# A change to a kernel

A Trainium2 kernel in Tile for eight cores. Each change is traced through the code before it is run; then its result is given, and at the end why.

## The reference

~~~python
import numpy as np
import jax
import jax.numpy as jnp
def _softmax(x, axis=-1):
    return jax.nn.softmax(x, axis=axis)
def _gelu(x):
    return jax.nn.gelu(x, approximate=True)
def _silu(x):
    return jax.nn.silu(x)
def _sigmoid(x):
    return jax.nn.sigmoid(x)
def _layernorm(x, axis=-1, eps=1e-05):
    m = jnp.mean(x, axis=axis, keepdims=True)
    v = jnp.var(x, axis=axis, keepdims=True)
    return (x - m) / jnp.sqrt(v + eps)
def _scatter_add(tgt, idx, src, axis=0):
    return tgt.at[idx].add(src)
def _segment_sum(src, seg, n):
    return jax.ops.segment_sum(src, seg, n)
kernel_name = 'mk_adaln_d1_jaxref_r4_23281b'
def setup_float32(seed: int=0):
    np.random.seed(seed)
    _w = jnp.asarray
    def _L0_attn_setup():
        import jax, jax.numpy as jnp
        import numpy as np
        B, T, C = (64, 64, 256)
        N_HEAD, HEAD_SIZE, KV_RANK = (16, 64, 128)
        BLOCK_SIZE = 64
        key = jax.random.key(0)
        ks = jax.random.split(key, 5)
        HD = N_HEAD * HEAD_SIZE
        def init(k, shape):
            fan_in = shape[0]
            bound = 1.0 / np.sqrt(fan_in)
            return jax.random.uniform(k, shape, jnp.float32, -bound, bound)
        return {'x': jax.random.normal(ks[0], (B, T, C), jnp.float32), 'w_kv_down': init(ks[1], (C, KV_RANK)), 'w_kv_up': init(ks[2], (KV_RANK, 2 * HD)), 'w_q': init(ks[3], (C, HD)), 'w_out': init(ks[4], (HD, C))}
    _L0_attn_in = _L0_attn_setup()
    def _L0_ffn_setup():
        import jax, jax.numpy as jnp
        import numpy as np
        E, K, D, F = (8, 2, 256, 1024)
        EPS = 1e-06
        B, S = (2, 256)
        key = jax.random.key(0)
        ks = jax.random.split(key, 6)
        s_in = 1.0 / np.sqrt(D)
        s_mid = 1.0 / np.sqrt(F)
        return {'x': jax.random.normal(ks[0], (B, S, D), dtype=jnp.float32), 'Wg': jax.random.normal(ks[1], (D, E), dtype=jnp.float32) * s_in, 'gamma': jnp.ones((E, D), dtype=jnp.float32), 'beta': jnp.zeros((E, D), dtype=jnp.float32), 'W1': jax.random.normal(ks[2], (E, D, F), dtype=jnp.float32) * s_in, 'b1': jnp.zeros((E, F), dtype=jnp.float32), 'W2': jax.random.normal(ks[3], (E, F, D), dtype=jnp.float32) * s_mid, 'b2': jnp.zeros((E, D), dtype=jnp.float32)}
    _L0_ffn_in = _L0_ffn_setup()
    _L0_c = _w((lambda *s: np.random.randn(*s).astype(np.float32) * 0.05)(4, 256))
    _L0_wmod = _w((lambda *s: np.random.randn(*s).astype(np.float32) * 0.05)(256, 6 * 256) * 256 ** (-0.5))
    _d = {'L0_attn_x': _L0_attn_in['x'], 'L0_attn_w_kv_down': _L0_attn_in['w_kv_down'], 'L0_attn_w_kv_up': _L0_attn_in['w_kv_up'], 'L0_attn_w_q': _L0_attn_in['w_q'], 'L0_attn_w_out': _L0_attn_in['w_out'], 'L0_ffn_Wg': _L0_ffn_in['Wg'], 'L0_ffn_gamma': _L0_ffn_in['gamma'], 'L0_ffn_beta': _L0_ffn_in['beta'], 'L0_ffn_W1': _L0_ffn_in['W1'], 'L0_ffn_b1': _L0_ffn_in['b1'], 'L0_ffn_W2': _L0_ffn_in['W2'], 'L0_ffn_b2': _L0_ffn_in['b2'], 'L0_c': _L0_c, 'L0_wmod': _L0_wmod}
    _x0 = _d['L0_attn_x']
    _d['L0_attn_x'] = jax.random.normal(jax.random.fold_in(jax.random.key(0), 1), (4, 1024, 256), dtype=_x0.dtype)
    del _x0
    return _d
def reference_float32(L0_attn_x, L0_attn_w_kv_down, L0_attn_w_kv_up, L0_attn_w_q, L0_attn_w_out, L0_ffn_Wg, L0_ffn_gamma, L0_ffn_beta, L0_ffn_W1, L0_ffn_b1, L0_ffn_W2, L0_ffn_b2, L0_c, L0_wmod):
    def _L0_attn_ref(x, w_kv_down, w_kv_up, w_q, w_out):
        import jax, jax.numpy as jnp
        import numpy as np
        B, T, C = (64, 64, 256)
        N_HEAD, HEAD_SIZE, KV_RANK = (16, 64, 128)
        BLOCK_SIZE = 64
        Bx, Tx, Cx = x.shape
        HD = N_HEAD * HEAD_SIZE
        latent_kv = x @ w_kv_down
        kv = latent_kv @ w_kv_up
        k, v = (kv[..., :HD], kv[..., HD:])
        k = k.reshape(Bx, Tx, N_HEAD, HEAD_SIZE)
        v = v.reshape(Bx, Tx, N_HEAD, HEAD_SIZE)
        q = (x @ w_q).reshape(Bx, Tx, N_HEAD, HEAD_SIZE)
        scale = HEAD_SIZE ** (-0.5)
        att = jnp.einsum('bqhd,bkhd->bhqk', q, k) * scale
        causal = jnp.tril(jnp.ones((Tx, Tx), dtype=bool))
        att = jnp.where(causal, att, -jnp.inf)
        att = jax.nn.softmax(att, axis=-1)
        y = jnp.einsum('bhqk,bkhd->bqhd', att, v)
        y = y.reshape(Bx, Tx, HD)
        return y @ w_out
    def _L0_ffn_ref(x, Wg, gamma, beta, W1, b1, W2, b2):
        import jax, jax.numpy as jnp
        import numpy as np
        E, K, D, F = (8, 2, 256, 1024)
        EPS = 1e-06
        B, S = (2, 256)
        orig_shape = x.shape
        xf = x.reshape(-1, orig_shape[-1])
        scores = xf @ Wg
        w, idx = jax.lax.top_k(scores, K)
        w = jax.nn.softmax(w, axis=-1)
        mu = jnp.mean(xf, axis=-1, keepdims=True)
        var = jnp.var(xf, axis=-1, keepdims=True)
        xhat = (xf - mu) * jax.lax.rsqrt(var + EPS)
        normed = xhat[None, :, :] * gamma[:, None, :] + beta[:, None, :]
        h = jax.nn.relu(jnp.einsum('end,edf->enf', normed, W1) + b1[:, None, :])
        out = jnp.einsum('enf,efd->end', h, W2) + b2[:, None, :] + xf[None, :, :]
        cw = jnp.sum(w[..., None] * jax.nn.one_hot(idx, E, dtype=w.dtype), axis=1)
        y = jnp.einsum('ne,end->nd', cw, out)
        return y.reshape(orig_shape)
    x = L0_attn_x
    mod = (_silu(L0_c) @ L0_wmod).reshape(L0_c.shape[0], 6, 1, -1)
    sa, ca, ga, sb, cb, gb = (mod[:, 0], mod[:, 1], mod[:, 2], mod[:, 3], mod[:, 4], mod[:, 5])
    ga = (2 * (ga >= 0) - 1) * jnp.maximum(jnp.abs(ga), 0.25)
    gb = (2 * (gb >= 0) - 1) * jnp.maximum(jnp.abs(gb), 0.25)
    h = _layernorm(x, axis=-1) * (1 + ca) + sa
    x = x + ga * _L0_attn_ref(h, L0_attn_w_kv_down, L0_attn_w_kv_up, L0_attn_w_q, L0_attn_w_out)
    h = _layernorm(x, axis=-1) * (1 + cb) + sb
    x = x + gb * _L0_ffn_ref(h, L0_ffn_Wg, L0_ffn_gamma, L0_ffn_beta, L0_ffn_W1, L0_ffn_b1, L0_ffn_W2, L0_ffn_b2)
    return x
_drawn_inputs = setup_float32
def setup_float32(seed=0):
    import zlib
    import numpy as np
    out = dict(_drawn_inputs(seed))
    spreads = {'L0_ffn_gamma': (1.0, 0.6),
     'L0_ffn_beta': (0.0, 2.0),
     'L0_ffn_b1': (0.0, 2.0),
     'L0_ffn_b2': (0.0, 2.0)}
    factors = {'L0_attn_w_kv_down': 8.0,
     'L0_attn_w_kv_up': 8.0,
     'L0_attn_w_q': 8.0,
     'L0_attn_w_out': 8.0,
     'L0_ffn_Wg': 6.883,
     'L0_ffn_W1': 8.0,
     'L0_ffn_W2': 6.395}
    for name, (base, spread) in spreads.items():
        noise = np.random.default_rng([zlib.crc32(name.encode()), seed]).standard_normal(out[name].shape)
        drawn = base * np.exp(spread * noise) if base else spread * noise
        out[name] = jnp.asarray(drawn.astype(out[name].dtype))
    for name, factor in factors.items():
        out[name] = (out[name] * factor).astype(out[name].dtype)
    return out
def setup_inputs():
    return {k: jnp.asarray(v).astype(jnp.bfloat16) for k, v in setup_float32(0).items()}
def reference(**inputs):
    out = reference_float32(**{k: v.astype(jnp.float32) for k, v in inputs.items()})
    return jax.tree.map(lambda v: v.astype(jnp.bfloat16), out)
~~~

## The kernel

This version passes the check below. Parts that the changes do not touch are left out, as marked.

~~~python
from contextlib import ExitStack
import numpy as np
import concourse.bass as bass
import concourse.tile as tile
from concourse import mybir
F32 = mybir.dt.float32
F16 = mybir.dt.float16
BF = mybir.dt.bfloat16
U32 = mybir.dt.uint32
AF = mybir.ActivationFunctionType
ALU = mybir.AluOpType
AXX = mybir.AxisListType.X
P = 128
C = 112
def input_shard_spec():
    return {
        "L0_attn_x": (("core_a", "core_b"), None, None),
        "L0_c": (("core_a", "core_b"), None),
    }
def kernel(tc, ins, outs):
    nc = tc.nc
    x = ins["L0_attn_x"]
# ... lines 23 to 31 left out
    patk_d = nc.inline_tensor(np.tile(pat[:, 0:P], (1, 32)), name="patk_d")
    patq_d = nc.inline_tensor(np.tile(pat[:, P:2 * P], (1, 8)), name="patq_d")
# ... lines 34 to 37 left out
    with es:
        sb = es.enter_context(tc.sbuf_pool(name="const", bufs=1))
        ps = es.enter_context(tc.psum_pool(name="ps", bufs=1))
        def psS(name, dt=F32):
            return ps.tile([P, 512] if dt == F32 else [P, 1024], dt, name=name, tag="S", bufs=3)
        def psT(name):
            return ps.tile([P, 512], F32, name=name, tag="T", bufs=2)
        def psY(name, dt=F32):
            return ps.tile([P, 512] if dt == F32 else [P, 1024], dt, name=name, tag="Y", bufs=1)
        def psF(name, dt=F32):
            return ps.tile([P, 512] if dt == F32 else [P, 1024], dt, name=name, tag="F", bufs=2)
# ... lines 49 to 52 left out
        xs_t = [fr.tile([P, 2, 256], BF, name=f"xs{i}") for i in range(4)]
        wmod = fr.tile([P, 2, 1536], BF, name="wmod")
        wq = fr.tile([P, 2, 1024], BF, name="wq")
        wup = fr.tile([P, 2048], BF, name="wup")
        wdn = fr.tile([P, 2, 128], BF, name="wdn")
        vec = sb.tile([P, P], BF, name="vec")
        idf = sb.tile([P, P], F32, name="idf")
        flag = sb.tile([P, 1], F32, name="flag")
        cT = sb.tile([P, 2], BF, name="cT")
        wo = sb.tile([P, 8, 256], BF, name="wo")
        wg = sb.tile([P, 2, 8], BF, name="wg")
        b2 = sb.tile([8, 256], BF, name="b2")
        xo = sb.tile([P, 4, 256], BF, name="xo")
        tri = sb.tile([P, P], F16, name="tri")
        nc.scalar.dma_start(out=cT[:], in_=ins["L0_c"].rearrange("o (k p) -> p (o k)", p=P))
        nc.sync.dma_start(out=xs_t[0][0:1, 0, :], in_=x[0, 0:1, :])
        nc.sync.dma_start(out=xs_t[0][1:128, 0, :], in_=x[0, bass.ds(par, 127), :])
        nc.sync.dma_start(out=xs_t[0][:, 1, :], in_=x[0, bass.ds(par + 127, 128), :])
        nc.gpsimd.dma_start(out=idf[:], in_=ident_d[:, :])
        nc.scalar.dma_start(out=wmod[:, :, 0:512], in_=ins["L0_wmod"][:, 0:512].rearrange("(k p) f -> p k f", p=P))
        nc.scalar.dma_start(out=wdn[:], in_=ins["L0_attn_w_kv_down"].rearrange("(k p) f -> p k f", p=P))
        nc.scalar.dma_start(out=wup[:, 0:1024], in_=ins["L0_attn_w_kv_up"][:, 0:1024])
        nc.sync.dma_start(out=wq[:], in_=ins["L0_attn_w_q"].rearrange("(k p) f -> p k f", p=P))
        nc.sync.dma_start(out=xs_t[1][:], in_=x[0, bass.ds(par + 255, 256), :].rearrange("(k p) c -> p k c", p=P))
        nc.sync.dma_start(out=flag[:], in_=flag_d[bass.ds(pid, 1), :].rearrange("o p -> p o"))
        for i in range(2, 4):
            nc.sync.dma_start(out=xs_t[i][:], in_=x[0, bass.ds(par + (256 * i - 1), 256), :].rearrange("(k p) c -> p k c", p=P))
        nc.sync.dma_start(out=wup[:, 1024:2048], in_=ins["L0_attn_w_kv_up"][:, 1024:2048])
        def late_loads():
            for t_ in (wmod[0:1, 0, 512:513], wo[0:1, 0, 0:1], xo[0:1, 0, 0:1]):
                nc.gpsimd.tensor_copy(t_, QPs[0][0:1, 14, 0:1])
            nc.sync.dma_start(out=vec[2:18, :], in_=ins["L0_ffn_gamma"].rearrange("e (k p) -> (e k) p", p=P))
            nc.sync.dma_start(out=vec[18:34, :], in_=ins["L0_ffn_beta"].rearrange("e (k p) -> (e k) p", p=P))
            nc.sync.dma_start(out=vec[34:98, :], in_=ins["L0_ffn_b1"].rearrange("e (k p) -> (e k) p", p=P))
            nc.sync.dma_start(out=wmod[:, :, 512:1536], in_=ins["L0_wmod"][:, 512:1536].rearrange("(k p) f -> p k f", p=P))
            nc.sync.dma_start(out=wo[:], in_=ins["L0_attn_w_out"].rearrange("(k p) f -> p k f", p=P))
            nc.sync.dma_start(
                out=xo[:],
                in_=x[0].rearrange("(i r two) c -> r i two c", two=2, r=P)[:, :, bass.ds(par, 1), :].rearrange("r i o c -> r i (o c)"),
            )
            nc.sync.dma_start(out=tri[:], in_=tri_d[:, :])
            nc.sync.dma_start(out=wg[:], in_=ins["L0_ffn_Wg"].rearrange("(k p) f -> p k f", p=P))
            nc.sync.dma_start(out=b2[:], in_=ins["L0_ffn_b2"][:, :])
        wsrc = fr.tile([P, 512], F16, name="wsrc")
        nc.vector.memset(wsrc[:], 0.0)
        nc.vector.memset(vec[0:2, :], 0.0)
        tbl = fr.tile([P, 1], F32, name="tbl")
        nc.vector.memset(tbl[:], 0.0)
        nc.scalar.activation(tbl[:], tbl[:], AF.Exp)
        idh = sb.tile([P, P], F16, name="idh")
        idb = sb.tile([P, P], BF, name="idb")
        ones = sb.tile([P, P], F16, name="ones")
# ... lines 105 to 107 left out
        mhalf = sb.tile([P, 4], F32, name="mhalf")
        nc.gpsimd.memset(mhalf[:], -0.5)
        neg = sb.tile([P, 512], BF, name="neg")
        nc.gpsimd.memset(neg[:], 0.0)
        nc.gpsimd.affine_select(out=neg[:, 256:512], in_=neg[:, 256:512], pattern=[[-1, 256]], compare_op=ALU.is_ge,
                                fill=-1e30, base=1, channel_multiplier=2)
        iot = sb.tile([P, 8], F32, name="iot")
        nc.gpsimd.iota(iot[:], pattern=[[1, 8]], base=0, channel_multiplier=0, allow_small_or_imprecise_dtypes=True)
        iotC = sb.tile([P, C], F16, name="iotC")
        nc.gpsimd.iota(iotC[:], pattern=[[1, C]], base=-1024, channel_multiplier=0, allow_small_or_imprecise_dtypes=True)
        iotX = sb.tile([P, 256 - C], F16, name="iotX")
        nc.gpsimd.iota(iotX[:], pattern=[[1, 256 - C]], base=C - 1024, channel_multiplier=0, allow_small_or_imprecise_dtypes=True)
        Pt = at.tile([P, 4, 1024], BF, name="Pt")
        nc.gpsimd.memset(Pt[:, :, 0:64], 0.0)
        def rstd(dst, var, eps):
            nc.vector.tensor_scalar(out=dst, in0=var, scalar1=eps, scalar2=None, op0=ALU.add)
            nc.gpsimd.tensor_tensor(out=dst, in0=dst, in1=mhalf[:, 0:dst.shape[-1]], op=ALU.pow)
        def warm(n, name="warm"):
            w = psT(name)
            for _ in range(n):
                nc.tensor.matmul(w[:], wsrc[:, 0:128], wsrc[:], start=True, stop=True)
        warm(14)
        vT = sb.tile([P, 98], F32, name="vT")
        def vec_cols():
            pv = psF("pv", BF)
            nc.tensor.transpose(pv[:, 0:98], vec[0:98, :], idb[0:98, 0:98])
            nc.vector.tensor_copy(vT[:], pv[:, 0:98])
        sc = sb.tile([P, 2], F32, name="sc")
# ... lines 136 to 138 left out
        scb = sb.tile([P, 2], F16, name="scb")
# ... lines 140 to 144 left out
        modc = sb.tile([P, 4], F32, name="modc")
        nc.vector.tensor_copy(modc[:, 0:2], pm[:, 0:2])
        nc.vector.tensor_scalar(out=modc[:, 2:4], in0=pm[:, 2:4], scalar1=1.0, scalar2=None, op0=ALU.add)
        modr = sb.tile([P, 4, 256], F32, name="modr")
        ga, sbm, cbm, gb = (modr[:, j, :] for j in range(4))
        b2g = sb.tile([8, 256], F16, name="b2g")
        scr = sb.tile([P, 2, P], F16, name="scr")
        def mod_row(j):
            def f():
                s0 = (512, 768, 1024, 1280)[j]
                if j == 0:
                    for k in range(2):
                        nc.gpsimd.tensor_copy(scr[:, k, :], scb[:, k:k + 1].to_broadcast([P, P]))
                pr = psF("pr")
                for k in range(2):
                    nc.tensor.matmul(pr[:, 0:256], scr[:, k, :], wmod[:, k, s0:s0 + 256], start=(k == 0), stop=(k == 1))
                if j in (0, 3):
                    sg = at.tile([P, 256], F32, name="sg")
                    nc.vector.tensor_scalar(out=sg[:], in0=pr[:, 0:256], scalar1=0.0, scalar2=2.0, op0=ALU.is_ge, op1=ALU.mult)
                    nc.scalar.activation(modr[:, j, :], pr[:, 0:256], AF.Abs)
                    nc.gpsimd.tensor_scalar(out=modr[:, j, :], in0=modr[:, j, :], scalar1=0.25, scalar2=None, op0=ALU.max)
                    nc.vector.scalar_tensor_tensor(out=modr[:, j, :], in0=sg[:], scalar=-1.0, in1=modr[:, j, :], op0=ALU.add, op1=ALU.mult)
                elif j == 2:
                    nc.vector.tensor_scalar(out=modr[:, j, :], in0=pr[:, 0:256], scalar1=1.0, scalar2=None, op0=ALU.add)
                else:
                    nc.scalar.copy(modr[:, j, :], pr[:, 0:256])
                if j == 3:
                    nc.gpsimd.tensor_tensor(out=b2g[:], in0=b2[:], in1=modr[0:8, 3, :], op=ALU.mult)
            return f
        KP = fr.tile([P, 8, 1024], F16, name="KP")
        ka = at.tile([P, 16, 1024], F16, name="ka")
        V = at.tile([P, 8, 16, 65], F16, name="V")
        nc.gpsimd.memset(V[:, 1:8, :, 64:65], 1.0)
        qab = [at.tile([P, 2, 8, P], F16, name=f"qa{n}") for n in range(4)]
        def fillq(n):
            nc.sync.dma_start(out=qab[n][64:128, 1, :, :].rearrange("p h t -> p (h t)"), in_=patq_d[:, :])
            (nc.vector if n < 2 else nc.gpsimd).memset(qab[n][64:128, 0, :, :], 0.0)
        def fillk(i):
            nc.sync.dma_start(out=ka[64:128, :, 256 * i:256 * i + 256], in_=patk_d[:, :].rearrange("p (h t) -> p h t", h=16))
        QPs, qas, ysbs = {}, {}, {}
        QPz = [at.tile([P, 16, P], F16, name=f"QPz{n}") for n in range(2)]
        nc.vector.memset(QPz[0][:], 0.0)
        nc.gpsimd.memset(QPz[1][:], 0.0)
        def front(i):
            xs = xs_t[i]
            xn = fr.tile([P, 2, 256], F16, name="xn", bufs=2)
            hT = fr.tile([P, 2, 256], F16, name="hT", bufs=2)
            lat = fr.tile([P, 256], F16, name="lat", bufs=2)
            QP = QPz[i % 2]
            QPs[i] = QP
            for hf in range(2):
                qas[i, hf] = qab[(2 * i + hf) % 4]
            rs = fr.tile([P, 2], F32, name="rs", bufs=4)
            mv = fr.tile([P, 2, 2], F32, name="mv", bufs=4)
            def f0a():
                st = fr.tile([P, 2, 6], F32, name="st", bufs=2)
                for k in range(2):
                    nc.vector.bn_stats(st[:, k, :], xs[:, k, :])
                    nc.vector.bn_aggr(mv[:, k, :], st[:, k, :])
                rstd(rs[:], mv[:, :, 1], 1e-5)
            def f0b():
                for k in range(2):
                    nc.vector.tensor_scalar(out=xn[:, k, :], in0=xs[:, k, :], scalar1=mv[:, k, 0:1], scalar2=rs[:, k:k + 1],
                                            op0=ALU.subtract, op1=ALU.mult)
            def f1():
                pt = psF("pt", F16)
                for c in range(2):
                    for k in range(2):
                        nc.tensor.transpose(pt[:, 256 * c + 128 * k:256 * c + 128 * k + 128], xn[:, k, 128 * c:128 * c + 128], idh[:])
                if i == 0:
                    nc.vector.tensor_scalar(out=hT[:, 0, :], in0=pt[:, 0:256], scalar1=modc[:, 2:3], scalar2=modc[:, 0:1], op0=ALU.mult, op1=ALU.add)
                else:
                    nc.scalar.activation(hT[:, 0, :], pt[:, 0:256], AF.Identity, bias=modc[:, 0:1], scale=modc[:, 2:3])
                nc.scalar.activation(hT[:, 1, :], pt[:, 256:512], AF.Identity, bias=modc[:, 1:2], scale=modc[:, 3:4])
            def f2():
                pl = psF("pl")
                for c in range(2):
                    nc.tensor.matmul(pl[:, 0:256], wdn[:, c, :], hT[:, c, :], start=(c == 0), stop=(c == 1))
                nc.scalar.copy(lat[:], pl[:, 0:256])
            def fq(g):
                def f():
                    hTo = [hT[:, c, :].rearrange("p (n two) -> p n two", two=2)[:, :, 1] for c in range(2)]
                    pq = psF("pq")
                    for hq in range(4):
                        hp = 4 * g + hq
                        for c in range(2):
                            nc.tensor.matmul(pq[:, 128 * hq:128 * hq + 128], wq[:, c, 128 * hp:128 * hp + 128], hTo[c], start=(c == 0), stop=(c == 1))
                    for s in range(2):
                        dst = QP[64 * s:64 * s + 64, 8 * g + s:8 * g + 8:2, :]
                        src = pq[64 * s:64 * s + 64, :].rearrange("p (h q) -> p h q", q=P)
                        if i == 0 and s == 1:
                            nc.vector.tensor_scalar(out=dst, in0=src, scalar1=0.125, scalar2=None, op0=ALU.mult)
                        else:
                            nc.scalar.mul(dst, src, 0.125)
                return f
            def qdma(hf):
                def f():
                    for s in range(2):
                        for v in range(2):
                            nc.sync.dma_start(out=qas[i, hf][0:64, v, s::2, :], in_=QP[64 * s:64 * s + 64, 8 * hf + s:8 * hf + 8:2, :])
                return f
            def fk(g):
                def f():
                    pk = psF("pk")
                    for hq in range(2):
                        hp = 2 * g + hq
                        nc.tensor.matmul(pk[:, 256 * hq:256 * hq + 256], wup[:, 128 * hp:128 * hp + 128], lat[:], start=True, stop=True)
                    cpy = nc.vector.tensor_copy if (i == 0 and g % 2 == 0) else nc.scalar.copy
                    cpy(KP[:, 2 * g:2 * g + 2, 256 * i:256 * i + 256], pk[:].rearrange("p (h t) -> p h t", h=2))
                    if g % 2 == 1:
                        for s in range(2):
                            nc.sync.dma_start(out=ka[0:64, 4 * (g - 1) + s:4 * g + 4:2, 256 * i:256 * i + 256],
                                              in_=KP[64 * s:64 * s + 64, 2 * g - 2:2 * g + 2, 256 * i:256 * i + 256])
                return f
            def fv(k, n):
                def f():
                    kb = 2 * i + k
                    pvv = psF("pvv")
                    nc.tensor.matmul(pvv[:], lat[:, 128 * k:128 * k + 128], wup[:, 1024 + 512 * n:1536 + 512 * n], start=True, stop=True)
                    src = pvv[:].rearrange("p (h d) -> p h d", d=64)
                    if kb == 0:
                        nc.scalar.activation(V[:, kb, 8 * n:8 * n + 8, 0:64], src, AF.Copy, scale=flag[:, 0:1])
                        if n == 0:
                            nc.vector.tensor_scalar(out=V[:, 0, :, 64], in0=ones[:, 0:16], scalar1=flag[:, 0:1], scalar2=None, op0=ALU.mult)
                    else:
                        nc.scalar.copy(V[:, kb, 8 * n:8 * n + 8, 0:64], src)
# ... lines 271 to 274 left out
        def maxp(i, hf):
            n = 256 * (i + 1)
            st = {}
            def alloc():
                if "mg" not in st:
                    st["mg"] = at.tile([P, 8], F32, name="mg", bufs=3)
                    st["ma"] = at.tile([P, 8], F32, name="ma", bufs=3)
                return st["mg"], st["ma"]
            tri256 = neg[:, 256:512]
            def scores(sm, c0, j, n0, w, masked):
                hp = 4 * hf + j
                for s in range(2):
                    nc.tensor.matmul(sm[s][:, c0:c0 + w], QPs[i][:, 2 * hp + s, :], KP[:, hp, n0:n0 + w],
                                     start=(c0 == 0), stop=not masked and c0 + w == 512)
            def bulk(j, n0, last):
                def f():
                    mg, ma = alloc()
                    sm = [psS("sm0"), psS("sm1")]
                    scores(sm, 0, j, n0, 512, last)
                    for s in range(2):
                        if last:
                            nc.tensor.matmul(sm[s][:, 256:512], idb[:], tri256, start=False, stop=True)
                        h = 2 * j + s
                        nc.vector.tensor_reduce(out=(mg if last else ma)[:, h:h + 1], in_=sm[s][:], axis=AXX, op=ALU.max)
                return f
            def tail(j):
                def f():
                    mg, ma = alloc()
                    sm = [psS("sm0"), psS("sm1")]
                    for a in range(2):
                        scores(sm, 256 * a, j + a, n - 256, 256, True)
                    for s in range(2):
                        for a in range(2):
                            nc.tensor.matmul(sm[s][:, 256 * a:256 * a + 256], idb[:], tri256, start=False, stop=(a == 1))
                        nc.vector.tensor_reduce(out=mg[:, 2 * j + s:2 * j + s + 3:2], in_=sm[s][:].rearrange("p (a t) -> p a t", a=2), axis=AXX, op=ALU.max)
                return f
            def fin():
                with tc.high_priority():
                    fin_()
            def fin_():
                mn = at.tile([P, 16], F32, name="mn", bufs=2)
                if n > 512:
                    nc.vector.tensor_tensor(out=st["mg"][:], in0=st["mg"][:], in1=st["ma"][:], op=ALU.max)
                nc.vector.tensor_scalar(out=mn[:].rearrange("p (v h) -> p v h", v=2), in0=st["mg"][:].unsqueeze(1).to_broadcast([P, 2, 8]),
                                        scalar1=-1.0, scalar2=None, op0=ALU.mult)
                pmt = psF("pmt")
                nc.tensor.transpose(pmt[0:16, 0:128], mn[:], idf[:])
                mt = at.tile([16, P], F16, name="mt", bufs=2)
# ... lines 323 to 338 left out
        def attn_steps(i, hf):
            if hf == 0:
                ysbs[i] = sb.tile([P, 1024], F16, name="ysb", bufs=4)
# ... lines 342 to 344 left out
            def step(hx):
                def f():
                    qa = qas[i, hf]
                    segs = [(2 * i + 1, 64)] + [(kb, 128) for kb in range(2 * i + 1)]
                    banks = [segs[0:4], segs[4:]] if i > 1 else [segs]
                    s0 = slot[0]
                    slot[0] = (slot[0] + per) % 4
                    off = 64
                    for bank in banks:
                        sT = psT("sT")
                        col = 0
                        for u in range(per):
                            hl = hx + u
                            h = 8 * hf + hl
                            for kb, w in bank:
                                kk = slice(128 * kb, 128 * kb + 128)
                                if kb == 2 * i + 1:
                                    nc.tensor.matmul(sT[:, col:col + 64], ka[:, h, kk], qa[:, 1, hl, 64:128], start=True, stop=True)
                                elif kb == 2 * i:
                                    nc.tensor.matmul(sT[:, col:col + 64], ka[:, h, kk], qa[:, 1, hl, 0:64], start=True, stop=True)
                                    nc.tensor.matmul(sT[:, col + 64:col + 128], ka[:, h, kk], qa[:, 0, hl, 64:128], start=True, stop=True)
                                else:
                                    nc.tensor.matmul(sT[:, col:col + 128], ka[:, h, kk], qa[:, 0, hl, :], start=True, stop=True)
                                col += w
                        wid = col // per
                        if per == 1:
                            nc.scalar.activation(Pt[:, s0, off:off + wid], sT[:, 0:wid], AF.Exp)
                        else:
                            nc.scalar.activation(Pt[:, s0:s0 + per, off:off + wid], sT[:, 0:col].rearrange("p (u w) -> p u w", u=per), AF.Exp)
                        off += wid
                    def pvmm():
                        for u in range(per):
                            hl = hx + u
                            h = 8 * hf + hl
                            g = hl // 3
                            g0, gn = 3 * g, min(3, 8 - 3 * g)
                            if hl == g0:
                                yps[g] = psY("yp")
                            yp = yps[g]
                            if i > 9 and hl != g0 + gn - 1:
                                nc.tensor.matmul(yp[:, 256:512], idb[:], Pt[:, s0 + u, 0:256], start=True, stop=True)
                            c0 = 65 * (hl - g0)
                            for n, kb in enumerate([2 * i + 1] + list(range(2 * i + 1))):
                                nc.tensor.matmul(yp[:, c0:c0 + 65], Pt[:, s0 + u, 128 * n:128 * n + 128], V[:, kb, h, :],
                                                 start=(n == 0), stop=(n == 2 * i + 1))
                            if hl == g0 + gn - 1:
                                yv = yp[:, 0:65 * gn].rearrange("p (h d) -> p h d", d=65)
                                rl = at.tile([P, 3], F32, name="rl", bufs=3)
                                nc.vector.reciprocal(rl[:, 0:gn], yv[:, :, 64])
                                h0 = 512 * hf + 64 * g0
                                nc.vector.tensor_tensor(out=ysb[:, h0:h0 + 64 * gn].rearrange("p (h d) -> p h d", d=64), in0=yv[:, :, 0:64],
                                                        in1=rl[:, 0:gn].unsqueeze(2).to_broadcast([P, gn, 64]), op=ALU.mult)
                    while pend:
                        pend.pop(0)()
                    pend.append(pvmm)
                return f
            return [step(hx) for hx in range(0, 8, per)]
        def flush():
            while pend:
                pend.pop(0)()
        rr = sb.tile([P, 4, 256], F32, name="rr")
        xh = sb.tile([P, 4, 256], F16, name="xh")
        csum = sb.tile([P, 8], F32, name="csum")
        cwh = sb.tile([P, 4, 8], F16, name="cwh")
        selh = sb.tile([P, 4, 8], F16, name="selh")
        posm = sb.tile([P, 4, 8], F32, name="posm")
        cwT = sb.tile([8, 4, P], F16, name="cwT")
        mine = sb.tile([P, 4, 256], BF, name="mine")
        def wg_colsum():
            pg = psF("pgs")
            for c in range(2):
                nc.tensor.matmul(pg[:, 0:8], ones[:], wg[:, c, :], start=(c == 0), stop=(c == 1))
            nc.vector.tensor_copy(csum[:], pg[:, 0:8])
        def post(i):
            st_ = {}
            def p0():
                yT = sb.tile([P, 8, P], F16, name="yT", bufs=1)
                st_["yT"] = yT
                pyt = psF("pyt", F16)
                for c in range(8):
                    nc.tensor.transpose(pyt[:, 128 * c:128 * c + 128], ysbs[i][:, 128 * c:128 * c + 128], idh[:])
                nc.scalar.copy(yT[:].rearrange("p c q -> p (c q)"), pyt[:])
            def p1():
# ... lines 428 to 431 left out
                x2 = sb.tile([P, 256], F32, name="x2", bufs=2)
                xf = sb.tile([P, 256], F32, name="xf", bufs=2)
                nc.vector.tensor_tensor(out=x2[:], in0=po[:, 0:256], in1=ga, op=ALU.mult)
                (nc.vector if i == 3 else nc.gpsimd).tensor_tensor(out=x2[:], in0=x2[:], in1=xo[:, i, :], op=ALU.add)
                st = sb.tile([P, 6], F32, name="st2", bufs=2)
                mv = sb.tile([P, 2], F32, name="mv2", bufs=2)
                mv3 = sb.tile([P, 2], F32, name="mv3", bufs=2)
                rs = sb.tile([P, 1], F32, name="rs2", bufs=2)
                rs3 = sb.tile([P, 1], F32, name="rs3", bufs=2)
                sd3 = sb.tile([P, 1], F32, name="sd3", bufs=2)
# ... lines 442 to 446 left out
                st3 = sb.tile([P, 6], F32, name="st3", bufs=2)
# ... lines 448 to 455 left out
            def p2():
                mv3, sd3 = st_["mv3"], st_["sd3"]
                pxt = psF("pxt", F16)
                for c in range(2):
                    nc.tensor.transpose(pxt[:, 128 * c:128 * c + 128], xh[:, i, 128 * c:128 * c + 128], idh[:])
                xhT = sb.tile([P, 256], F16, name="xhT", bufs=2)
                nc.scalar.copy(xhT[:], pxt[:, 0:256])
                st_["xhT"] = xhT
            def p3():
# ... lines 465 to 468 left out
                tmp8 = sb.tile([P, 8], F32, name="tmp8", bufs=2)
                scr8 = sb.tile([P, 8], F32, name="scr8", bufs=2)
                top = sb.tile([P, 8], F32, name="top", bufs=2)
                tix = sb.tile([P, 8], U32, name="tix", bufs=2)
                tixf = sb.tile([P, 2], F32, name="tixf", bufs=2)
                dw = sb.tile([P, 1], F32, name="dw", bufs=2)
                w12 = sb.tile([P, 2], F32, name="w12", bufs=2)
                oh = sb.tile([P, 2, 8], F32, name="oh", bufs=2)
# ... lines 477 to 490 left out
            def p4():
                pp = psF("pp")
                nc.tensor.matmul(pp[:, 0:8], tri[:], selh[:, i, :], start=True, stop=(i % 2 == 0))
                if i % 2 == 1:
                    nc.tensor.matmul(pp[:, 0:8], ones[:], selh[:, i - 1, :], start=False, stop=True)
                nc.vector.scalar_tensor_tensor(out=posm[:, i, :], in0=selh[:, i, :], scalar=-1024.0, in1=pp[:, 0:8], op0=ALU.mult, op1=ALU.add)
# ... lines 497 to 500 left out
        def load_w(pool, e, gate=True):
            w1 = pool.tile([P, 2, 1024], BF, name=f"w1_{e}")
            w2 = pool.tile([P, 8, 256], BF, name=f"w2_{e}")
            ws[e] = (w1, w2)
            def g1():
                if gate:
                    nc.gpsimd.tensor_copy(w1[0:1, 0, 0:1], last_mt[0][0:1, 0:1])
                nc.sync.dma_start(out=w1[:], in_=ins["L0_ffn_W1"][e].rearrange("(k p) f -> p k f", p=P))
            def g2():
                if gate:
                    nc.gpsimd.tensor_copy(w2[0:1, 0, 0:1], last_mt[0][0:1, 0:1])
                nc.sync.dma_start(out=w2[:], in_=ins["L0_ffn_W2"][e].rearrange("(k p) f -> p k f", p=P))
            return [g1, g2]
        def dispatch(b):
            pool = sb if b == 0 else fp[0]
            Sel = sb.tile([P, 2, 8, C], F16, name="Sel", bufs=1)
            nT = pool.tile([P, 8, 2, C], F16, name="nT")
            SelT = pool.tile([C, 8, 2, P], F16, name="SelT")
            cws = sb.tile([C, 8], F32, name="cws", bufs=2)
            Sels[b], ns[b], SelTs[b], cwss[b] = Sel, nT, SelT, cws
            def dsel(eg):
                def f():
                    for t in range(2):
                        for e in range(4 * eg, 4 * eg + 4):
                            nc.vector.tensor_scalar(out=Sel[:, t, e, :], in0=iotC[:], scalar1=posm[:, 2 * b + t, e:e + 1], scalar2=None, op0=ALU.is_equal)
                return f
            def dg(eg, c):
                def f():
                    pgt = (psS if b == 0 else psT)("pgt")
                    for t in range(2):
                        nc.tensor.matmul(pgt[:, 0:4 * C], xh[:, 2 * b + t, 128 * c:128 * c + 128],
                                         Sel[:, t, 4 * eg:4 * eg + 4, :].rearrange("p e j -> p (e j)"), start=(t == 0), stop=(t == 1))
                    for q in range(4):
                        e = 4 * eg + q
                        gcol, bcol = vT[:, 2 + 2 * e + c:3 + 2 * e + c], vT[:, 18 + 2 * e + c:19 + 2 * e + c]
                        if q % 2:
                            nc.scalar.activation(nT[:, e, c, :], pgt[:, C * q:C * q + C], AF.Identity, bias=bcol, scale=gcol)
                        else:
                            nc.vector.tensor_scalar(out=nT[:, e, c, :], in0=pgt[:, C * q:C * q + C], scalar1=gcol, scalar2=bcol, op0=ALU.mult, op1=ALU.add)
                return f
            def dt(eq):
                def f():
                    pst = psF("pst", F16)
                    for q in range(4):
                        for t in range(2):
                            nc.tensor.transpose(pst[0:C, 256 * q + 128 * t:256 * q + 128 * t + 128], Sel[:, t, 4 * eq + q, :], idh[:])
                    dst = SelT[:, 4 * eq:4 * eq + 4, :, :].rearrange("p e t q -> p (e t q)")
                    if eq % 2:
                        nc.scalar.copy(dst, pst[0:C, :])
                    else:
                        nc.vector.tensor_copy(dst, pst[0:C, :])
                return f
            def dw():
                pcw = psF("pcw")
                for e in range(8):
                    for t in range(2):
                        nc.tensor.matmul(pcw[0:C, e:e + 1], Sel[:, t, e, :], cwh[:, 2 * b + t, e:e + 1], start=(t == 0), stop=(t == 1))
                nc.vector.tensor_copy(cws[:], pcw[0:C, 0:8])
                pct = psF("pct", F16)
                for t in range(2):
                    nc.tensor.transpose(pct[0:8, 128 * t:128 * t + 128], cwh[:, 2 * b + t, :], idh[:])
                nc.vector.tensor_copy(cwT[:, 2 * b:2 * b + 2, :].rearrange("p t q -> p (t q)"), pct[0:8, 0:256])
            return [dsel(0), dg(0, 0), dg(0, 1), dsel(1), dg(1, 0), dg(1, 1), dw, dt(0), dt(1)]
        def ffn(b):
            nT, SelT, cws = ns[b], SelTs[b], cwss[b]
            ysl = sb.tile([C, 8, 256], F16, name="ysl", bufs=1)
            hids = {}
            def l1(e):
                def f():
                    w1, w2 = ws[e]
                    hid = sb.tile([P, 8, C], F16, name="hid", bufs=2)
                    hids[e] = hid
                    for g in range(2):
                        ph = psS("ph")
                        for q in range(4):
                            fi = 4 * g + q
                            for c in range(2):
                                nc.tensor.matmul(ph[:, C * q:C * q + C], w1[:, c, 128 * fi:128 * fi + 128], nT[:, e, c, :], start=(c == 0), stop=(c == 1))
                        for q in range(4):
                            fi = 4 * g + q
                            bcol = vT[:, 34 + 8 * e + fi:35 + 8 * e + fi]
                            if q % 2 == 0 or (b == 0 and e < 6):
                                nc.scalar.activation(hid[:, fi, :], ph[:, C * q:C * q + C], AF.Relu, bias=bcol)
                            else:
                                nc.vector.tensor_scalar(out=hid[:, fi, :], in0=ph[:, C * q:C * q + C], scalar1=bcol, scalar2=0.0, op0=ALU.add, op1=ALU.max)
                return f
            def l2(e):
                def f():
                    w1, w2 = ws[e]
                    pa = psT("pa")
                    for fi in range(8):
                        nc.tensor.matmul(pa[0:C, 0:256], hids[e][:, fi, :], w2[:, fi, :], start=(fi == 0), stop=(fi == 7))
                    nc.vector.scalar_tensor_tensor(out=ysl[:, e, :], in0=pa[0:C, 0:256], scalar=cws[:, e:e + 1], in1=modr[0:C, 3, :], op0=ALU.mult, op1=ALU.mult)
                return f
            def comb(t):
                def f():
                    i = 2 * b + t
                    pc = psT("pc")
                    nc.tensor.matmul(pc[:, 0:256], cwT[:, i, :], b2g[:, :], start=True, stop=False)
                    for e in range(8):
                        nc.tensor.matmul(pc[:, 0:256], SelT[:, e, t, :], ysl[:, e, :], start=False, stop=(e == 7))
                    nc.vector.tensor_tensor(out=mine[:, i, :], in0=pc[:, 0:256], in1=rr[:, i, :], op=ALU.add)
                return f
            return [l1(0)] + [g for e in range(8) for g in ([l1(e + 1)] if e < 7 else []) + [l2(e)]], [comb(0), comb(1)]
        cnt = sb.tile([1, 1], mybir.dt.int32, name="cnt")
        def count_max():
            pn = psF("pn")
            for b in range(2):
                for t in range(2):
                    nc.tensor.matmul(pn[:, 8 * b:8 * b + 8], ones[:], selh[:, 2 * b + t, :], start=(t == 0), stop=(t == 1))
            cf = sb.tile([1, 1], F32, name="cf")
            nc.vector.tensor_reduce(out=cf[:], in_=pn[0:1, 0:16], axis=AXX, op=ALU.max)
            nc.vector.tensor_copy(cnt[:], cf[:])
        def spill(pool, e):
            R = 256 - C
            R2 = R // 2
            pe4 = pool.tile([P, 4], F32, name="pe4", bufs=1)
            ce4 = pool.tile([P, 4], F16, name="ce4", bufs=1)
            gb4 = pool.tile([P, 2, 2], F32, name="gb4", bufs=1)
            be = pool.tile([P, 8], F32, name="be", bufs=1)
            w1 = pool.tile([P, 2, 1024], BF, name="w1x", bufs=1)
            w2 = pool.tile([P, 8, 256], BF, name="w2x", bufs=1)
            Sx = pool.tile([P, 4, R], F16, name="Sx", bufs=1)
            nx = pool.tile([P, 2, 2, R], F16, name="nx", bufs=1)
            hx = pool.tile([P, 8, 2, R], F16, name="hx", bufs=1)
            SxT = pool.tile([R2, 4, 2, P], F16, name="SxT", bufs=1)
            yx = pool.tile([R2, 2, 2, 256], F16, name="yx", bufs=1)
            cx = pool.tile([R2, 4], F32, name="cx", bufs=1)
# ... lines 629 to 673 left out
        def run(fg, bg):
            done = 0
            for n, f in enumerate(fg):
                f()
                want = (len(bg) * (n + 1) + len(fg) - 1) // len(fg)
                while done < want:
                    bg[done]()
                    done += 1
        def mix(a, b):
            out_, ia, ib = [], 0, 0
            while ia < len(a) or ib < len(b):
                if ib >= len(b) or (ia < len(a) and ia * len(b) <= ib * len(a)):
                    out_.append(a[ia])
                    ia += 1
                else:
                    out_.append(b[ib])
                    ib += 1
            return out_
        wl = [load_w(sb, e) for e in range(3)]
        hooks[1, 1], hooks[2, 0], hooks[2, 1] = wl
        mx = {(i, hf): maxp(i, hf) for i in range(4) for hf in range(2)}
        m = [mx[i, hf] for i in range(4) for hf in range(2)]
        s0, fa0, q0, fv0 = front(0)
        s0()
        for f in fa0:
            f()
        fillk(0)
        for n in range(4):
            fillq(n)
        for f in q0 + m[0]:
            f()
        s1, fa1, q1, fv1 = front(1)
        s1()
        for f in fa1[0:2] + m[1][0:2] + fa1[2:] + m[1][2:]:
            f()
        late_loads()
        fillk(1)
        s2, fa2, q2, fv2 = front(2)
        s2()
        run(attn_steps(0, 0), q1[0:1] + mix(m[2], fv0 + fa2[0:3] + [vec_cols]))
        run(attn_steps(0, 1), q1[1:] + mix(m[3], fa2[3:] + fv1 + [mod_row(j) for j in range(4)]))
        fillk(2)
        s3, fa3, q3, fv3 = front(3)
        s3()
        p0 = post(0)
# ... lines 719 to 730 left out
        f0, c0 = ffn(0)
# ... lines 732 to 737 left out
        def hot(f):
            def g():
                with tc.high_priority():
                    f()
            return g
        gp = es.enter_context(tc.sbuf_pool(name="gather", bufs=1))
        def gather(i):
            every = gp.tile([P, 8, 256], BF, name=f"every{i}")
            with tc.collective(replica_groups=[list(range(8))], shared_outs=[every[:]], sems=1) as cc:
                (recv,) = cc.sems
                cc.remote_dma_broadcast_einops(every[:], mine[:, i, :], remote_sem=recv, repeat="R p f -> S p R f")
                cc.wait_inc(recv, 16, acquire=[every[:]])
            dst = out.rearrange("b (i r two) c -> i r b (two c)", two=2, r=P)[i]
            nc.sync.dma_start(out=dst, in_=every[:].rearrange("p (b two) c -> p b (two c)", two=2))
# ... lines 752 to 768 left out
~~~

## The check

Each version is built for the chip and then run in the instruction-level simulator with its race detector on. The run must end, and the outputs must be finite and agree with the reference within bounds. A version can fail by a data race, a semaphore race, a deadlock, NaN or inf, wrong values, a read of memory that it has not written, or a refusal by the build. The simulator fills memory that was never written with NaN and refuses most reads of bytes that still belong to an earlier tile. Tile gives a tile its slot at its first write; tiles of one tag take their slots in the order in which the code first writes them, while other ready work may be reordered; a deadlock over slots is found when the kernel is built.

## Change 1, to the kernel above

~~~diff
--- before.py
+++ after.py
@@ -69,9 +69,9 @@
         nc.sync.dma_start(out=xs_t[0][1:128, 0, :], in_=x[0, bass.ds(par, 127), :])
         nc.sync.dma_start(out=xs_t[0][:, 1, :], in_=x[0, bass.ds(par + 127, 128), :])
         nc.gpsimd.dma_start(out=idf[:], in_=ident_d[:, :])
-        nc.scalar.dma_start(out=wmod[:, :, 0:512], in_=ins["L0_wmod"][:, 0:512].rearrange("(k p) f -> p k f", p=P))
-        nc.scalar.dma_start(out=wdn[:], in_=ins["L0_attn_w_kv_down"].rearrange("(k p) f -> p k f", p=P))
-        nc.scalar.dma_start(out=wup[:, 0:1024], in_=ins["L0_attn_w_kv_up"][:, 0:1024])
+        nc.sync.dma_start(out=wmod[:, :, 0:512], in_=ins["L0_wmod"][:, 0:512].rearrange("(k p) f -> p k f", p=P))
+        nc.sync.dma_start(out=wdn[:], in_=ins["L0_attn_w_kv_down"].rearrange("(k p) f -> p k f", p=P))
+        nc.sync.dma_start(out=wup[:, 0:1024], in_=ins["L0_attn_w_kv_up"][:, 0:1024])
         nc.sync.dma_start(out=wq[:], in_=ins["L0_attn_w_q"].rearrange("(k p) f -> p k f", p=P))
         nc.sync.dma_start(out=xs_t[1][:], in_=x[0, bass.ds(par + 255, 256), :].rearrange("(k p) c -> p k c", p=P))
         nc.sync.dma_start(out=flag[:], in_=flag_d[bass.ds(pid, 1), :].rearrange("o p -> p o"))
@@ -80,7 +80,7 @@
         nc.sync.dma_start(out=wup[:, 1024:2048], in_=ins["L0_attn_w_kv_up"][:, 1024:2048])
         def late_loads():
             for t_ in (wmod[0:1, 0, 512:513], wo[0:1, 0, 0:1], xo[0:1, 0, 0:1]):
-                nc.gpsimd.tensor_copy(t_, QPs[0][0:1, 14, 0:1])
+                nc.gpsimd.tensor_copy(t_, QPs[0][0:1, 7, 0:1])
             nc.sync.dma_start(out=vec[2:18, :], in_=ins["L0_ffn_gamma"].rearrange("e (k p) -> (e k) p", p=P))
             nc.sync.dma_start(out=vec[18:34, :], in_=ins["L0_ffn_beta"].rearrange("e (k p) -> (e k) p", p=P))
             nc.sync.dma_start(out=vec[34:98, :], in_=ins["L0_ffn_b1"].rearrange("e (k p) -> (e k) p", p=P))
@@ -118,7 +118,6 @@
         iotX = sb.tile([P, 256 - C], F16, name="iotX")
         nc.gpsimd.iota(iotX[:], pattern=[[1, 256 - C]], base=C - 1024, channel_multiplier=0, allow_small_or_imprecise_dtypes=True)
         Pt = at.tile([P, 4, 1024], BF, name="Pt")
-        nc.gpsimd.memset(Pt[:, :, 0:64], 0.0)
         def rstd(dst, var, eps):
             nc.vector.tensor_scalar(out=dst, in0=var, scalar1=eps, scalar2=None, op0=ALU.add)
             nc.gpsimd.tensor_tensor(out=dst, in0=dst, in1=mhalf[:, 0:dst.shape[-1]], op=ALU.pow)
@@ -174,7 +173,6 @@
         KP = fr.tile([P, 8, 1024], F16, name="KP")
         ka = at.tile([P, 16, 1024], F16, name="ka")
         V = at.tile([P, 8, 16, 65], F16, name="V")
-        nc.gpsimd.memset(V[:, 1:8, :, 64:65], 1.0)
         qab = [at.tile([P, 2, 8, P], F16, name=f"qa{n}") for n in range(4)]
         def fillq(n):
             nc.sync.dma_start(out=qab[n][64:128, 1, :, :].rearrange("p h t -> p (h t)"), in_=patq_d[:, :])
@@ -184,7 +182,6 @@
         QPs, qas, ysbs = {}, {}, {}
         QPz = [at.tile([P, 16, P], F16, name=f"QPz{n}") for n in range(2)]
         nc.vector.memset(QPz[0][:], 0.0)
-        nc.gpsimd.memset(QPz[1][:], 0.0)
         def front(i):
             xs = xs_t[i]
             xn = fr.tile([P, 2, 256], F16, name="xn", bufs=2)
@@ -230,7 +227,7 @@
                         for c in range(2):
                             nc.tensor.matmul(pq[:, 128 * hq:128 * hq + 128], wq[:, c, 128 * hp:128 * hp + 128], hTo[c], start=(c == 0), stop=(c == 1))
                     for s in range(2):
-                        dst = QP[64 * s:64 * s + 64, 8 * g + s:8 * g + 8:2, :]
+                        dst = QP[64 * s:64 * s + 64, 8 * s + 4 * g:8 * s + 4 * g + 4, :]
                         src = pq[64 * s:64 * s + 64, :].rearrange("p (h q) -> p h q", q=P)
                         if i == 0 and s == 1:
                             nc.vector.tensor_scalar(out=dst, in0=src, scalar1=0.125, scalar2=None, op0=ALU.mult)
@@ -240,8 +237,9 @@
             def qdma(hf):
                 def f():
                     for s in range(2):
-                        for v in range(2):
-                            nc.sync.dma_start(out=qas[i, hf][0:64, v, s::2, :], in_=QP[64 * s:64 * s + 64, 8 * hf + s:8 * hf + 8:2, :])
+                        (nc.gpsimd if i == 0 else nc.sync).dma_start(
+                            out=qas[i, hf][0:64, :, 4 * s:4 * s + 4, :].rearrange("p v h q -> p v (h q)"),
+                            in_=QP[64 * s:64 * s + 64, 8 * s + 4 * hf:8 * s + 4 * hf + 4, :].rearrange("p h q -> p (h q)").unsqueeze(1).to_broadcast([64, 2, 512]))
                 return f
             def fk(g):
                 def f():
@@ -284,7 +282,7 @@
             def scores(sm, c0, j, n0, w, masked):
                 hp = 4 * hf + j
                 for s in range(2):
-                    nc.tensor.matmul(sm[s][:, c0:c0 + w], QPs[i][:, 2 * hp + s, :], KP[:, hp, n0:n0 + w],
+                    nc.tensor.matmul(sm[s][:, c0:c0 + w], QPs[i][:, 8 * s + hp, :], KP[:, hp, n0:n0 + w],
                                      start=(c0 == 0), stop=not masked and c0 + w == 512)
             def bulk(j, n0, last):
                 def f():
@@ -294,7 +292,7 @@
                     for s in range(2):
                         if last:
                             nc.tensor.matmul(sm[s][:, 256:512], idb[:], tri256, start=False, stop=True)
-                        h = 2 * j + s
+                        h = 4 * s + j
                         nc.vector.tensor_reduce(out=(mg if last else ma)[:, h:h + 1], in_=sm[s][:], axis=AXX, op=ALU.max)
                 return f
             def tail(j):
@@ -306,7 +304,7 @@
                     for s in range(2):
                         for a in range(2):
                             nc.tensor.matmul(sm[s][:, 256 * a:256 * a + 256], idb[:], tri256, start=False, stop=(a == 1))
-                        nc.vector.tensor_reduce(out=mg[:, 2 * j + s:2 * j + s + 3:2], in_=sm[s][:].rearrange("p (a t) -> p a t", a=2), axis=AXX, op=ALU.max)
+                        nc.vector.tensor_reduce(out=mg[:, 4 * s + j:4 * s + j + 2], in_=sm[s][:].rearrange("p (a t) -> p a t", a=2), axis=AXX, op=ALU.max)
                 return f
             def fin():
                 with tc.high_priority():
@@ -356,15 +354,16 @@
                         for u in range(per):
                             hl = hx + u
                             h = 8 * hf + hl
+                            hq = 4 * (hl % 2) + hl // 2
                             for kb, w in bank:
                                 kk = slice(128 * kb, 128 * kb + 128)
                                 if kb == 2 * i + 1:
-                                    nc.tensor.matmul(sT[:, col:col + 64], ka[:, h, kk], qa[:, 1, hl, 64:128], start=True, stop=True)
+                                    nc.tensor.matmul(sT[:, col:col + 64], ka[:, h, kk], qa[:, 1, hq, 64:128], start=True, stop=True)
                                 elif kb == 2 * i:
-                                    nc.tensor.matmul(sT[:, col:col + 64], ka[:, h, kk], qa[:, 1, hl, 0:64], start=True, stop=True)
-                                    nc.tensor.matmul(sT[:, col + 64:col + 128], ka[:, h, kk], qa[:, 0, hl, 64:128], start=True, stop=True)
+                                    nc.tensor.matmul(sT[:, col:col + 64], ka[:, h, kk], qa[:, 1, hq, 0:64], start=True, stop=True)
+                                    nc.tensor.matmul(sT[:, col + 64:col + 128], ka[:, h, kk], qa[:, 0, hq, 64:128], start=True, stop=True)
                                 else:
-                                    nc.tensor.matmul(sT[:, col:col + 128], ka[:, h, kk], qa[:, 0, hl, :], start=True, stop=True)
+                                    nc.tensor.matmul(sT[:, col:col + 128], ka[:, h, kk], qa[:, 0, hq, :], start=True, stop=True)
                                 col += w
                         wid = col // per
                         if per == 1:
@@ -695,15 +694,19 @@
         m = [mx[i, hf] for i in range(4) for hf in range(2)]
         s0, fa0, q0, fv0 = front(0)
         s0()
-        for f in fa0:
+        s1, fa1, q1, fv1 = front(1)
+        fa0[0]()
+        s1()
+        for f in fa0[1:]:
             f()
         fillk(0)
+        for f in q0 + m[0]:
+            f()
+        nc.gpsimd.memset(Pt[:, :, 0:64], 0.0)
+        nc.gpsimd.memset(QPz[1][:], 0.0)
+        nc.gpsimd.memset(V[:, 1:8, :, 64:65], 1.0)
         for n in range(4):
             fillq(n)
-        for f in q0 + m[0]:
-            f()
-        s1, fa1, q1, fv1 = front(1)
-        s1()
         for f in fa1[0:2] + m[1][0:2] + fa1[2:] + m[1][2:]:
             f()
         late_loads()
~~~

### Trace

1. The diff, hunk by hunk.
- Loads: `wmod[:, :, 0:512]`, `wdn` and `wup[:, 0:1024]` move from the scalar queue to the sync queue.
- `late_loads`: the gate reads QPs[0] slot 7 in place of 14.
- Three gpsimd memsets leave their places: `Pt[:, :, 0:64]`, the ones column of `V` and `QPz[1]`.
- `fq`: destination slot 2*hp+s becomes 8*s+hp.
- `qdma`: four DMAs per half become two with a broadcast source, on gpsimd for i == 0.
- `scores`, `bulk`, `tail`: the QP slot is 8*s+hp, and the mg/ma column is 4*s+j.
- `attn_steps`: the qa slot is hq = 4*(hl%2)+hl//2.
- Driver: `front(1)`/`s1()` move forward, the three memsets go after `q0 + m[0]`, and the `fillq` loop also goes after `q0 + m[0]`.

2. Load queues. Both queues are HWDGE, and the Trainium skill's DMA page says that all issuing engines share the same 16 DMA engines. The destinations and sources are the same bytes. Consumers wait through Tile's semaphores, so moving a queue only changes time.

3. Does the new QP layout hold each head once? `fq(0)`, s=0 writes slots 0:4 and s=1 writes 8:12. `fq(1)` writes 4:8 and 12:16. With hp = 4*g+hq, the slot is 8*s+hp. `scores` reads `QPs[i][:, 8 * s + hp, :]` against `KP[:, hp, ...]`, over all 128 partitions. The other 64 partitions of a slot must be zero: slots 0..7 get data only in partitions 0..63 and slots 8..15 only in 64..127. The full memsets of QPz[0] and QPz[1] supply the rest. Later tenants i=2 and i=3 write the same halves, so the zeros survive. This agrees.

4. Gate of `late_loads`. Slot 7 is s=0, hp=7, written on partitions 0..63 by `fq(1)`. Old slot 14 was also hp=7, s=0. Partition 0 holds data, and the call still comes before `front(2)` reuses QPz[0]. It closes.

5. `qdma` shapes. The destination `qas[i, hf][0:64, :, 4*s:4*s+4, :]` is [64, 2, 4, 128]. The last two dims are contiguous, giving [64, 2, 512]. The source is 4 slots of 128, merged to 512, then unsqueezed and broadcast to [64, 2, 512]. The skill's DMA page allows a source to repeat, and no destination element is named twice. Both sides are F16, so no cast occurs. For hf=1, s=1, slots 12:16 hold hp 4..7 odd heads, which land in qa slots 4..7. `hq` for hl = 2*j+s is 4*s+j: hl=0→0, hl=3→5, hl=7→7. This matches.

6. Maxima columns. `bulk` writes column 4*s+j. `tail(j)` writes 4*s+j and 4*s+j+1 for a = 0, 1. With j in {0, 2}, all eight columns are covered, and each equals the qa slot of the same head. `mn` repeats them for v = 0, 1, so `mt` rows are v*8+slot. Its order matches qa's [v, slot].

7. Delayed memsets. `QPz[1]` is zeroed before `fa1` runs, which holds i=1's `fq`. `s1()` is the normalisation prologue in use; front's return lines are left out. `Pt` is first read in `pvmm` of attention, and V's ones column likewise; both come after the new memsets. Could V's memset overwrite values? It touches column 64 of blocks 1:8 only, while `fv` writes columns 0:64, and block 0's column 64 is separate. It closes.

8. Early `front(1)` and `s1()`. `xn`, `hT` and `lat` have two buffers, `rs` and `mv` four, and `st` two. With two fronts live, each has its own slot. `front(2)` is still after `fa1`. No slot cycle appears.

9. `fillq` after `q0 + m[0]`. Does it collide with anything that those steps put into qab? `fillq(n)` covers rows 64:128 whole: `qab[n][64:128, 1, :, :]` by DMA from `patq_d`, and `memset(qab[n][64:128, 0, :, :], 0.0)`. `qdma` writes rows 0:64, so it is disjoint.

10. The running maximum is the other writer to examine. The exponent is `nc.scalar.activation(Pt[...], sT[...], AF.Exp)` with no bias, and the scores are single products `ka[:, h, kk]` by `qa[:, v, hq, ...]` over 128 partitions. Rows 0:64 of qa are the 64 head dims. A per-query negative maximum can therefore enter only through rows 64:128 of qa, paired with a constant row of `patk_d` in ka. `fin_` builds it: `mn` is -1 times the maximum, copied for both v, transposed to `pmt[0:16, 0:128]`, then held in `mt` [16, P] F16. The lines that move `mt` to qa are left out (323 to 338), but the product structure leaves it no other destination region.

11. When does that write happen for (i=0, hf=0)? For i=0, n = 256, so the halves consist of `tail(0)`, `tail(2)` and then `fin`. The driver's split `m[1][0:2] + fa1[2:] + m[1][2:]` fits two tails followed by `fin`. So `m[0]` contains its `fin`, and the loop `for f in q0 + m[0]` traces the write of the negated maxima into qab[0] rows within 64:128, since `qas[0, 0]` is `qab[0]`.

12. Then `fillq(0)` follows in program order. Tile orders the overlapping writes, so no race results: the maxima land first, then the memset puts 0 over v=0 and the pattern DMA overwrites v=1. Before the change, `fillq` preceded `m[0]` and the maxima came last. No later printed step writes qab[0]'s maxima before `attn_steps(0, 0)`; qab[0] returns only for i=2, hf=0.

13. Other halves: qab[1] gets its maximum in `m[1]`, after the fill; qab[2] and qab[3] later still. Only heads 0..7 of i=0 lose their shift.

14. Size of unshifted scores. `w_kv_down` and `w_q` are uniform within ±0.5 (std 0.29); with normalised h over 256 terms, q and latent have std about 4.6. `w_kv_up` is within ±0.707 (std 0.41), giving k a std of about 21. The dot over 64 dims, times 0.125, has std about 97. fp32 exp overflows near 88.7, so with up to 256 keys, eight heads and 128 queries many scores exceed it. Pt (BF) holds inf; the PV product gives inf or NaN, the ones column gives inf, `reciprocal` gives 0, and inf*0 in `tensor_tensor` is NaN in `ysb`. The NaN flows through `p0` into the output.

15. Weighing. The relabelling of heads is consistent throughout, and the moved memsets keep their order before readers. The fault is the moved `fillq` loop: it erases the maxima of the first half on every schedule, since dependencies fix the order. A milder outcome, finite wrong values, would need scores below about 88, which the weight factors exclude. The uncertainty is the left-out `mt` lines. The forecast is inf, then NaN, in the first block's attention.

Verdict before the run: it produces NaN or inf (chance of passing: 8 in 100).

### Result

The version produced NaN or inf.

~~~text
concourse.bass_interp.WorkerFailure: Worker process crashed during simulation: 1 (exit code 1), 2 (exit code 1), 3 (exit code 1), 4 (exit code 1), 5 (exit code 1), 6 (exit code 1), 7 (exit code 1), 8 (exit code 1)
Worker 1 raised bass_rust.NonfiniteError: dt.float32@sT_469_set:[[512, 128], [1, 384]]_acted has 5906 nonfinite elements, 12.015787760416668%
(The other workers' errors are in this exception's `raised`, and on stderr.)
~~~

## Trying a fix

Step 12 found it: `fillq(0)`, traced after `q0 + m[0]`, erases the maxima of i=0, hf=0 from qab[0]. The message's 384 columns are two heads of 192 (64 + 128), an i=0 bank with `per` likely 2, and 5906 of 128*384 exponentials are nonfinite.

~~~diff
--- before.py
+++ after.py
@@ -701,4 +701,5 @@
             f()
         fillk(0)
+        fillq(0)
         for f in q0 + m[0]:
             f()
@@ -706,5 +707,5 @@
         nc.gpsimd.memset(QPz[1][:], 0.0)
         nc.gpsimd.memset(V[:, 1:8, :, 64:65], 1.0)
-        for n in range(4):
+        for n in range(1, 4):
             fillq(n)
         for f in fa1[0:2] + m[1][0:2] + fa1[2:] + m[1][2:]:
~~~

The fill of qab[0] now precedes the write of its negated maxima, so the exponent is shifted again. qab[1] to qab[3] keep the late fill, which precedes `m[1]` and the later maxima; their `qdma` rows 0:64 are disjoint. No tile or byte is added. The remaining risks are the left-out `mt` lines, should they assume another slot order or touch another qab early, and a hidden fault in the new head layout. Both look small. Chance of passing: 90 in 100.

The patched version passed the check.

The run confirms that filling qab[0] before its maxima is enough; it was not run on a chip. The patch cures the fault and gives up only the late fill of qab[0]: the fills of qab[1] to qab[3] and the three memsets stay late. The passing run bears out the cause's guess that the left-out lines put the maxima of i=0, hf=0 into qab[0] inside `m[0]`. No other printed place needs mending.

## Why change 1 failed

Step 12 has the cause. The deciding rule is program order in the code: Tile keeps overlapping writes in the order in which they are traced, so a constant fill traced after a computed value wins, without a race. Before the change the `fillq` loop stood ahead of `q0 + m[0]`, and that order alone protected the maxima's rows. On a chip (not run) the failing version's instructions erase the same maxima, so the output would be harmed too.

The trace in hindsight. The forecast was right, and step 12 decided it. Steps 10 and 11 rest on left-out lines (how `mt` reaches `qa`, and that `m[0]` holds its `fin`), and both runs support them. Step 13 also holds: the patched version passes with `fillq(1)` to `fillq(3)` left late. Step 14's later path through `reciprocal` to NaN in `ysb` was not reached, because the run stopped at the exp. The relabelled heads, the broadcast `qdma` and the three moved memsets all stand in the patched version, which passed with them together.

To carry over. When a constant fill of a tile is moved later, list every step it now follows that writes the same rows, including rows that an intermediate result fills. Program order makes the fill win without any race report.
